# A change to a kernel

A Trainium2 kernel in raw Bass. Each change is traced through the code before it is run; then its result is given, and at the end why.

## The inputs

From the reference program:

~~~python
kernel_name = 'mk_seq_postln_d1_jaxref_r8_f6368e'
_drawn_inputs = setup_inputs
def setup_inputs(seed: int=0):
    np.random.seed(seed)
    _w = jnp.asarray
    def _L0_attn_setup():
        import jax, jax.numpy as jnp
        import numpy as np
        N_HEAD = 16
        N_EMBD = 128
        key = jax.random.key(seed)
        k1, k2 = jax.random.split(key)
        x = jax.random.normal(k1, (2, 256, N_EMBD), dtype=jnp.float32)
        w_qkv = jax.random.normal(k2, (N_EMBD, 3 * N_EMBD), dtype=jnp.float32) * N_EMBD ** (-0.5)
        return {'x': x, 'w_qkv': w_qkv}
    _L0_attn_in = _L0_attn_setup()
    def _L0_ffn_setup():
        import jax, jax.numpy as jnp
        import numpy as np
        DIM = 128
        HIDDEN = 384
        SCALE = 1.0 / 127.0
        def _dequant(w_int, dtype):
            return w_int.astype(dtype) * jnp.asarray(SCALE, dtype)
        key = jax.random.key(seed)
        k_x, k_g, k_u, k_d = jax.random.split(key, 4)
        x = jax.random.normal(k_x, (4, 256, DIM), dtype=jnp.float32)
        w_gate = jax.random.randint(k_g, (HIDDEN, DIM), -127, 128, dtype=jnp.int32)
        w_up = jax.random.randint(k_u, (HIDDEN, DIM), -127, 128, dtype=jnp.int32)
        w_down = jax.random.randint(k_d, (DIM, HIDDEN), -127, 128, dtype=jnp.int32)
        return {'x': x, 'w_gate': w_gate, 'w_up': w_up, 'w_down': w_down}
    _L0_ffn_in = _L0_ffn_setup()
    _d = {'L0_attn_x': _L0_attn_in['x'], 'L0_attn_w_qkv': _L0_attn_in['w_qkv'], 'L0_ffn_w_gate': _L0_ffn_in['w_gate'], 'L0_ffn_w_up': _L0_ffn_in['w_up'], 'L0_ffn_w_down': _L0_ffn_in['w_down']}
    _x0 = _d['L0_attn_x']
    _d['L0_attn_x'] = jax.random.normal(jax.random.fold_in(jax.random.key(seed), 1), (8, 512, 128), dtype=_x0.dtype)
    del _x0
    return _d
def setup_inputs(seed=0):
    import zlib
    import numpy as np
    out = dict(_drawn_inputs(seed))
    spreads = {}
    factors = {}
    for name, (base, spread) in spreads.items():
        noise = np.random.default_rng([zlib.crc32(name.encode()), seed]).standard_normal(out[name].shape)
        drawn = base * np.exp(spread * noise) if base else spread * noise
        out[name] = jnp.asarray(drawn.astype(out[name].dtype))
    for name, factor in factors.items():
        out[name] = (out[name] * factor).astype(out[name].dtype)
    return out
~~~

## The kernel

This version passes the check below.

~~~python
from contextlib import ExitStack
import concourse.bass as bass
from concourse import mybir
F32 = mybir.dt.float32
BF16 = mybir.dt.bfloat16
I32 = mybir.dt.int32
ALU = mybir.AluOpType
ACT = mybir.ActivationFunctionType
AX = mybir.AxisListType
P = 128
B, T, C = 8, 512, 128
H, D = 16, 8
HID = 384
NB = T // P
HG = 4
NG = H // HG
SLOTS = 5
UNITS = 2 * SLOTS
QG = T // 64
MX_BANKS = 9
PARTS = 3
TERMS = PARTS * PARTS
KQ = TERMS * D
BF16_ONES = (1 + 127 / 2 ** 16)
KZ = 96
KS = KZ + PARTS
NM_DMAS = 16 * PARTS * 2
LAG = 2
VW = 32
MASKED = -3.0e38
SM_SCALE = 1.0 / float(D) ** 0.5
W_SCALE = 1.0 / 127.0
EPS = 1e-5
HC = HID // P
def key_block_place(h, j):
    return ((h, 0), (HG + h, 0), (2 * HG + h // 2, 256 * (h % 2)), (HG + h, 384))[j]
def max_segments(bank):
    pair, n = bank // 4, bank % 4
    if bank == 2 * 4:
        return [(0, 3, 0), (1, 3, 256)]
    return [(pair, 7 - n, 0)] + ([(pair, n - 1, 64 * (8 - n))] if n else [])
def attention_ffn(nc, x, w_qkv, w_gate, w_up, w_down, out):
    ctx = ExitStack()
    with ctx:
        def sb(name, shape, dt):
            return ctx.enter_context(nc.sbuf_tensor(name, shape, dt))
        def sem(name):
            return ctx.enter_context(nc.semaphore(name))
        psum = ctx.enter_context(nc.psum_tensor("psum", [P, 8, 512], F32))
        st_ps = [psum[:, 0:2, :], psum[:, 2:4, :]]
        mx_ps = [psum[:, 4, :], psum[:, 5, :]]
        pv_ps = psum[:, 6, :]
        misc = psum[:, 7, :]
        identf = sb("identf", [P, P], F32)
        identb = sb("identb", [P, P], BF16)
        mask = sb("mask", [P, T], F32)
        wqkv = sb("wqkv", [P, 3 * C], F32)
        wraw = sb("wraw", [P, 3, HID], I32)
        wdeq = sb("wdeq", [P, 3, HID], F32)
        wT = sb("wT", [P, 3, HID], F32)
        xa = sb("xa", [P, NB, C], F32)
        xT = sb("xT", [P, T], F32)
        res = sb("res", [P, B * NB, C], F32)
        r1 = sb("r1", [P, T], F32)
        parts = sb("parts", [P, 2, PARTS, T], BF16)
        qx = [sb(f"qx{u}", [P, H, T], BF16) for u in range(2)]
        kx = [sb(f"kx{u}", [P, H, T], BF16) for u in range(2)]
        vx = [sb(f"vx{u}", [P, NB, H, VW], F32) for u in range(2)]
        negmax = [sb(f"negmax{u}", [P, HG // 2 * QG], F32) for u in range(2)]
        nm_rest = [sb(f"nm_rest{u}", [P, HG * NB], F32) for u in range(2)]
        nm_parts = sb("nm_parts", [P, P // (HG * NB), HG * NB], BF16)
        nm_T = sb("nm_T", [PARTS * HG * NB, P], BF16)
        pt = [sb(f"pt{u}", [P, UNITS, 512], F32) for u in range(2)]
        oT = sb("oT", [P, T], F32)
        rsum = sb("rsum", [P, NB * HG], F32)
        attn = sb("attn", [P, NB, H, D], F32)
        scr_q = [nc.dram_tensor(f"scr_q{u}", (H * D, TERMS, T), BF16, kind="Internal").ap() for u in range(2)]
        scr_k = [nc.dram_tensor(f"scr_k{u}", (H * D, TERMS, T), BF16, kind="Internal").ap() for u in range(2)]
        stats = sb("stats", [P, 2, NB, 6], F32)
        mv = sb("mv", [P, 2, NB, 2], F32)
        veps = sb("veps", [P, 2, NB], F32)
        rstd = sb("rstd", [P, 2, NB], F32)
        minus_half = sb("minus_half", [P, NB], F32)
        x1 = [sb(f"x1_{u}", [P, NB, C], F32) for u in range(2)]
        x1T = [sb(f"x1T{u}", [P, T], F32) for u in range(2)]
        sg = [sb(f"sg{u}", [P, T], F32) for u in range(2)]
        hid = sb("hid", [P, HC, T], F32)
        r2 = sb("r2", [P, NB, C], F32)
        yo = [sb(f"yo{u}", [P, NB, C], F32) for u in range(2)]
        x_in = sem("x_in")
        res_in = sem("res_in")
        w_in = sem("w_in")
        wff_in = sem("wff_in")
        const_made = sem("const_made")
        zeroed = sem("zeroed")
        v_zeroed = sem("v_zeroed")
        pool_gate = sem("pool_gate")
        dve_gate = sem("dve_gate")
        ones_made = sem("ones_made")
        v_ones = sem("v_ones")
        xt_made = sem("xt_made")
        q_made = sem("q_made")
        k_made = sem("k_made")
        v_made = sem("v_made")
        nm_turned = sem("nm_turned")
        xt_copied = sem("xt_copied")
        hi_made = sem("hi_made")
        rest_made = sem("rest_made")
        mid_made = sem("mid_made")
        lo_made = sem("lo_made")
        scr_written = sem("scr_written")
        qk_loaded = [[sem(f"qk_loaded{u}{g}") for g in range(NG)] for u in range(2)]
        v_copied = sem("v_copied")
        mx_full = sem("mx_full")
        mx_reduced = sem("mx_reduced")
        nm_hi = sem("nm_hi")
        nm_rst = sem("nm_rst")
        nm_mid = sem("nm_mid")
        nm_split = sem("nm_split")
        nm_copied = sem("nm_copied")
        nm_loaded = sem("nm_loaded")
        st_full = sem("st_full")
        exp_done = sem("exp_done")
        diag_done = sem("diag_done")
        pv_done = sem("pv_done")
        attn_made = sem("attn_made")
        res_made = sem("res_made")
        out_stored = [sem(f"out_stored{u}") for u in range(2)]
        ot_copied = sem("ot_copied")
        o_turned = sem("o_turned")
        rs_made = sem("rs_made")
        wff_deq = sem("wff_deq")
        wff_turned = sem("wff_turned")
        wff_copied = sem("wff_copied")
        st1_made = sem("st1_made")
        mv1_made = sem("mv1_made")
        ve1_made = sem("ve1_made")
        rstd1_made = sem("rstd1_made")
        x1_made = sem("x1_made")
        x1_turned = sem("x1_turned")
        x1t_copied = sem("x1t_copied")
        gate_full = sem("gate_full")
        up_full = sem("up_full")
        silu_done = sem("silu_done")
        hid_made = sem("hid_made")
        y_full = sem("y_full")
        r2_made = sem("r2_made")
        st2_made = sem("st2_made")
        mv2_made = sem("mv2_made")
        ve2_made = sem("ve2_made")
        rstd2_made = sem("rstd2_made")
        yo_made = sem("yo_made")
        x_v = x.rearrange("b (n p) c -> b p n c", p=P)
        out_v = out.rearrange("b (n p) c -> b p n c", p=P)
        def bodies(eng, body):
            with eng.Fori(0, (B - 2) // 2) as i:
                for u in range(2):
                    body(i, u, True, True)
            body((B - 2) // 2, 0, False, True)
            body((B - 2) // 2, 1, False, False)
        def fills(i, u, n):
            return i + (u + n // NG) // 2 + 1, (u + n // NG) % 2
        def whole_batches(eng, step):
            step(0, 0, True, False)
            with eng.Fori(0, (B - 4) // 2) as i:
                step(2 * i + 1, 1, False, False)
                step(2 * i + 2, 0, False, False)
            step(B - 3, 1, False, False)
            step(B - 2, 0, False, False)
            step(B - 1, 1, False, True)
        block = ctx.enter_context(nc.Block())
        @block.sync
        def _(sp):
            def load_x(b):
                sp.dma_start(xa[:], x_v[bass.ds(b, 1)].rearrange("a p n c -> (a p) n c")).then_inc(x_in, 16)
            def write_parts(b, u):
                sp.wait_ge(lo_made, 2 * b + 1)
                for t in range(PARTS):
                    sp.dma_start(scr_q[u][:, t::PARTS, :], parts[:, 0]).then_inc(scr_written, 16)
                sp.wait_ge(lo_made, 2 * b + 2)
                for t in range(PARTS):
                    sp.dma_start(scr_k[u][:, PARTS * t:PARTS * t + PARTS, :], parts[:, 1]).then_inc(scr_written, 16)
            def read_rows(b, u):
                sp.wait_ge(scr_written, 16 * 2 * PARTS * b + 16 * 2 * PARTS)
                for g in range(NG):
                    for dst, scr in ((qx[u], scr_q[u]), (kx[u], scr_k[u])):
                        src = scr[g * HG * D:(g + 1) * HG * D].rearrange("(h d) e t -> (d e) h t", h=HG)
                        sp.dma_start(dst[0:KQ, g * HG:(g + 1) * HG, :], src).then_inc(qk_loaded[u][g], 16)
            def load_negmax(m, u, g):
                sp.wait_ge(nm_copied, m + 1)
                for t in range(PARTS):
                    for f in range(2):
                        h = g * HG + 2 * f
                        sp.dma_start(qx[u][KZ + t:KZ + t + 1, h:h + 2, :].rearrange("p e (i q) -> p (e i) q", q=64),
                                     nm_T[t * 2 * QG:(t + 1) * 2 * QG, 64 * f:64 * f + 64]).then_inc(nm_loaded, 16)
            for u in range(2):
                sp.sem_inc(out_stored[u], 16)
            load_x(0)
            sp.dma_start(wqkv[:], w_qkv).then_inc(w_in, 16)
            sp.wait_ge(xt_made, 1)
            load_x(1)
            for n, w in enumerate((w_gate, w_up)):
                sp.dma_start(wraw[:, n, :].rearrange("p (c d) -> p c d", c=HC),
                             w.rearrange("(c p) d -> p c d", p=P)).then_inc(wff_in, 16)
            sp.dma_start(wraw[:, 2, :], w_down).then_inc(wff_in, 16)
            write_parts(0, 0)
            sp.wait_ge(zeroed, 3)
            sp.wait_ge(ones_made, 1)
            read_rows(0, 0)
            write_parts(1, 1)
            sp.wait_ge(zeroed, 4)
            sp.wait_ge(ones_made, 2)
            read_rows(1, 1)
            load_negmax(0, 0, 0)
            load_negmax(1, 0, 1)
            def body(i, u, prep, more):
                b = 2 * i + u
                if prep:
                    sp.wait_ge(xt_made, b + 2)
                    load_x(b + 2)
                x_b = x_v[bass.ds(b, 1)].rearrange("a p n c -> (a p) n c")
                sp.dma_start(res[:, bass.ds(NB * b, NB), :], x_b).then_inc(res_in, 16)
                for n in range(NG):
                    if more or n + 2 < NG:
                        load_negmax(NG * b + n + 2, fills(i, u, n + 2)[1], (n + 2) % NG)
                    if n == 2 and prep:
                        for g in range(NG):
                            sp.wait_ge(qk_loaded[u][g], 32 * fills(i, u, 0)[0])
                        write_parts(b + 2, u)
                if prep:
                    sp.wait_ge(st_full, SLOTS * NG * b + SLOTS * NG)
                    read_rows(b + 2, u)
            bodies(sp, body)
            with sp.Fori(0, B // 2) as i:
                for u in range(2):
                    sp.wait_ge(yo_made, NB * 2 * i + NB * (u + 1))
                    sp.dma_start(out_v[bass.ds(2 * i + u, 1)].rearrange("a p n c -> (a p) n c"),
                                 yo[u][:]).then_inc(out_stored[u], 16)
            for u in range(2):
                sp.wait_ge(out_stored[u], 16 + 16 * (B // 2))
        @block.tensor
        def _(pe):
            free = [None]
            def take_misc(then):
                if free[0] is not None:
                    pe.wait_ge(*free[0])
                free[0] = then
            def transposes4(dst, src):
                for n in range(NB):
                    last = pe.transpose(dst[:, P * n:P * n + P], src[:, P * n:P * n + P], identf[:])
                return last
            def turn_x(b):
                pe.wait_ge(x_in, 16 * b + 16)
                take_misc((xt_copied, b + 1))
                transposes4(misc, xa[:].rearrange("p n c -> p (n c)")).then_inc(xt_made, 1)
            def project_qk(b, n):
                pe.wait_ge(xt_copied, b + 1)
                take_misc((rest_made, 2 * b + n + 1))
                pe.matmul(misc, wqkv[:, C * n:C * n + C], xT[:], start=True, stop=True).then_inc((q_made, k_made)[n], 1)
            def project_v(b):
                pe.wait_ge(xt_copied, b + 1)
                take_misc((v_copied, b + 1))
                for n in range(NB):
                    last = pe.matmul(misc[:, C * n:C * n + C], xT[:, P * n:P * n + P], wqkv[:, 2 * C:3 * C],
                                     start=True, stop=True)
                last.then_inc(v_made, 1)
            def turn_negmax(m):
                pe.wait_ge(nm_split, m + 1)
                take_misc((nm_copied, m + 1))
                pe.transpose(misc[:, 0:P // 2].bitcast(BF16),
                             nm_parts[:].rearrange("p t c -> p (t c)"), identb[:]).then_inc(nm_turned, 1)
            def turn_out(G):
                pe.wait_ge(ot_copied, G + 2)
                take_misc((attn_made, G + 2))
                transposes4(misc, oT[:]).then_inc(o_turned, 1)
            def score_slot(G, u, g, s):
                if s == 0:
                    pe.wait_ge(nm_loaded, NM_DMAS * G + NM_DMAS)
                if not (isinstance(G, int) and G == 0 and s < 2):
                    pe.wait_ge(exp_done, SLOTS * G + s - 1)
                for bank in (2 * s, 2 * s + 1):
                    blocks = [(h, j) for h in range(HG) for j in range(NB) if key_block_place(h, j)[0] == bank]
                    for n, (h, j) in enumerate(blocks):
                        col, width = key_block_place(h, j)[1], T - P * j
                        last = pe.matmul(st_ps[(g * SLOTS + s) % 2][:, bank % 2, col:col + width],
                                         kx[u][0:KS, HG * g + h, P * j:P * j + P],
                                         qx[u][0:KS, HG * g + h, P * j:T], start=(n == 0),
                                         stop=(n == len(blocks) - 1), skip_group_check=True)
                last.then_inc(st_full, 1)
            def max_bank(M, u, g, filled, bank):
                if bank == 0:
                    pe.wait_ge(qk_loaded[u][g], 32 * filled)
                if not (isinstance(M, int) and MX_BANKS * M + bank < 2):
                    pe.wait_ge(mx_reduced, MX_BANKS * M + bank - 1)
                segments = max_segments(bank)
                for n, (pair, i, col) in enumerate(segments):
                    for f in range(2):
                        h, width = HG * g + pair + 2 * f, 64 * (i + 1)
                        last = pe.matmul(mx_ps[(MX_BANKS * g + bank) % 2][64 * f:64 * f + 64, col:col + width],
                                         qx[u][0:KZ, h, 64 * i:64 * i + 64], kx[u][0:KZ, h, 0:width],
                                         start=(n == 0), stop=(n == len(segments) - 1), skip_group_check=True)
                last.then_inc(mx_full, 1)
            def values(G, b, u, g, j):
                if j == 0:
                    pe.wait_ge(v_copied, b + 1)
                    pe.wait_ge(ot_copied, G + 1)
                pe.wait_ge(diag_done, NB * G + (1, 2, 4, 3)[j])
                if j == 0:
                    pe.wait_ge(exp_done, SLOTS * G + SLOTS)
                for h in range(HG):
                    bank, col = key_block_place(h, j)
                    last = pe.matmul(pv_ps[VW * h:VW * h + VW, P * j:T], vx[u][:, j, HG * g + h, :],
                                     pt[g % 2][:, bank, col:col + T - P * j], start=(j == 0), stop=(j == NB - 1),
                                     skip_group_check=True)
                if j == NB - 1:
                    last.then_inc(pv_done, 1)
            pe.sem_inc(pv_done, 1)
            pe.sem_inc(o_turned, 1)
            pe.wait_ge(const_made, 4)
            turn_x(0)
            pe.wait_ge(w_in, 16)
            project_qk(0, 0)
            project_qk(0, 1)
            project_v(0)
            turn_x(1)
            project_qk(1, 0)
            project_qk(1, 1)
            pe.wait_ge(wff_deq, 3)
            for n in range(3):
                take_misc((wff_copied, n + 1))
                for c in range(HC):
                    last = pe.transpose(misc[:, P * c:P * c + P], wdeq[:, n, P * c:P * c + P], identf[:])
                last.then_inc(wff_turned, 1)
            for M in range(LAG):
                for bank in range(MX_BANKS):
                    max_bank(M, 0, M, 1, bank)
                if M == 0:
                    turn_negmax(0)
            for s in range(SLOTS):
                score_slot(0, 0, 0, s)
                for bank in range(2 * s, min(2 * s + 2, MX_BANKS)):
                    max_bank(LAG, 0, LAG, 1, bank)
                if s == 1:
                    turn_negmax(1)
            free[0] = None
            def body(i, u, prep, more):
                b = 2 * i + u
                for n in range(NG if more else NG - 1):
                    G = NG * b + n + 1
                    for s in range(SLOTS):
                        score_slot(G, fills(i, u, n + 1)[1], (n + 1) % NG, s)
                        if more or n + 1 + LAG < NG:
                            filled, um = fills(i, u, n + 1 + LAG)
                            max_bank(G + LAG, um, (n + 1 + LAG) % NG, filled, 2 * s)
                        if s < NB:
                            values(G - 1, b, u, n, s)
                        if s == 0 and n == 2 and prep:
                            project_qk(b + 2, 0)
                        if s == 1 and (more or n + 2 < NG):
                            if n == 0:
                                pe.wait_ge(nm_copied, G + 1)
                                pe.wait_ge(attn_made, NG * b + 1)
                            turn_negmax(G + 1)
                        if s == 2:
                            if n == 0 and more:
                                project_v(b + 1)
                            if n == 1 and prep:
                                turn_x(b + 2)
                            if n == 2 and prep:
                                project_qk(b + 2, 1)
                        if (more or n + 1 + LAG < NG) and 2 * s + 1 < MX_BANKS:
                            max_bank(G + LAG, um, (n + 1 + LAG) % NG, filled, 2 * s + 1)
                        if s == SLOTS - 1:
                            turn_out(G - 1)
                free[0] = None
            bodies(pe, body)
            for j in range(NB):
                values(NG * B - 1, B - 1, 1, NG - 1, j)
            pe.wait_ge(attn_made, NG * B)
            turn_out(NG * B - 1)
            def turn_x1(c, u):
                pe.wait_ge(x1_made, NB * c + NB)
                if not (isinstance(c, int) and c == 0):
                    pe.wait_ge(x1t_copied, c)
                transposes4(psum[:, 0, :], x1[u][:].rearrange("p n c -> p (n c)")).then_inc(x1_turned, 1)
            def ffn(c, u, first, last_one):
                pe.wait_ge(x1t_copied, c + 1)
                for m in range(HC):
                    k = HC * u + m
                    if not (first and m < 2):
                        pe.wait_ge(silu_done, HC * c + m - 1)
                        pe.wait_ge(hid_made, HC * c + m - 1)
                    pe.matmul(psum[:, 1 + k % 2, :], wT[:, 0, P * m:P * m + P], x1T[u][:],
                              start=True, stop=True).then_inc(gate_full, 1)
                    pe.matmul(psum[:, 3 + k % 2, :], wT[:, 1, P * m:P * m + P], x1T[u][:],
                              start=True, stop=True).then_inc(up_full, 1)
                if not last_one:
                    turn_x1(c + 1, 1 - u)
                if not first:
                    pe.wait_ge(r2_made, c)
                for m in range(HC):
                    pe.wait_ge(hid_made, HC * c + m + 1)
                    for n in range(NB):
                        last = pe.matmul(psum[:, 5, C * n:C * n + C], hid[:, m, P * n:P * n + P],
                                         wT[:, 2, P * m:P * m + P], start=(m == 0 and n == 0),
                                         stop=(m == HC - 1 and n == NB - 1), skip_group_check=True)
                last.then_inc(y_full, 1)
            pe.wait_ge(wff_copied, 3)
            turn_x1(0, 0)
            whole_batches(pe, ffn)
        @block.scalar
        def _(act):
            copy = ACT.Copy
            def copy_xt(b):
                act.wait_ge(xt_made, b + 1)
                if not (isinstance(b, int) and b == 0):
                    act.wait_ge(k_made, b)
                    act.wait_ge(v_made, b)
                act.activation(xT[:], misc, copy).then_inc(xt_copied, 1)
            def first_part(b, n):
                act.wait_ge((q_made, k_made)[n], b + 1)
                if not (isinstance(b, int) and b == 0):
                    act.wait_ge(scr_written, 16 * 2 * PARTS * b)
                act.activation(parts[:, n, 0, :], misc, copy).then_inc(hi_made, 1)
            def copy_v(b, u):
                act.wait_ge(v_made, b + 1)
                if not (isinstance(b, int) and b < 2):
                    act.wait_ge(pv_done, NG * b - NG + 1)
                act.activation(vx[u][:, :, :, 0:D], misc.rearrange("p (n h d) -> p n h d", n=NB, h=H),
                               copy).then_inc(v_copied, 1)
            def exp_slot(G, g, s):
                act.wait_ge(st_full, SLOTS * G + s + 1)
                if s == 0 and not (isinstance(G, int) and G < 2):
                    act.wait_ge(pv_done, G)
                act.activation(pt[g % 2][:, 2 * s:2 * s + 2, :], st_ps[(g * SLOTS + s) % 2], ACT.Exp,
                               scale=SM_SCALE).then_inc(exp_done, 1)
            def copy_negmax(m):
                act.wait_ge(nm_turned, m + 1)
                if not (isinstance(m, int) and m == 0):
                    act.wait_ge(nm_loaded, NM_DMAS * m)
                act.activation(nm_T[:], misc[0:PARTS * HG * NB, 0:P // 2].bitcast(BF16), copy).then_inc(nm_copied, 1)
            def copy_out(G):
                act.wait_ge(pv_done, G + 2)
                act.wait_ge(o_turned, G + 1)
                act.activation(oT[:], pv_ps, copy).then_inc(ot_copied, 1)
            act.sem_inc(ot_copied, 1)
            copy_xt(0)
            first_part(0, 0)
            first_part(0, 1)
            act.wait_ge(v_ones, 2)
            copy_v(0, 0)
            copy_xt(1)
            first_part(1, 0)
            first_part(1, 1)
            for n in range(3):
                act.wait_ge(wff_turned, n + 1)
                act.activation(wT[:, n, :], misc[:, 0:HID], copy).then_inc(wff_copied, 1)
            copy_negmax(0)
            for s in range(SLOTS):
                exp_slot(0, 0, s)
                if s == 1:
                    copy_negmax(1)
            def body(i, u, prep, more):
                b = 2 * i + u
                for n in range(NG if more else NG - 1):
                    G = NG * b + n + 1
                    for s in range(SLOTS):
                        exp_slot(G, (n + 1) % NG, s)
                        if s == 0 and n == 2 and prep:
                            first_part(b + 2, 0)
                        if s == 1 and (more or n + 2 < NG):
                            copy_negmax(G + 1)
                        if s == 2:
                            if n == 0 and more:
                                copy_v(b + 1, 1 - u)
                            if n == 1 and prep:
                                copy_xt(b + 2)
                            if n == 2 and prep:
                                first_part(b + 2, 1)
                        if s == 3:
                            copy_out(G - 1)
            bodies(act, body)
            copy_out(NG * B - 1)
            def copy_x1t(c, u):
                act.wait_ge(x1_turned, c + 1)
                if not (isinstance(c, int) and c < 2):
                    act.wait_ge(up_full, HC * c - HC)
                act.activation(x1T[u][:], psum[:, 0, :], copy).then_inc(x1t_copied, 1)
            def ffn(c, u, first, last_one):
                for m in range(HC):
                    k = HC * u + m
                    act.wait_ge(gate_full, HC * c + m + 1)
                    if not (first and m < 2):
                        act.wait_ge(hid_made, HC * c + m - 1)
                    act.activation(sg[k % 2][:], psum[:, 1 + k % 2, :], ACT.Silu).then_inc(silu_done, 1)
                if not last_one:
                    copy_x1t(c + 1, 1 - u)
            copy_x1t(0, 0)
            whole_batches(act, ffn)
        @block.vector
        def _(dve):
            def rest(b, n):
                dve.wait_ge(hi_made, 2 * b + n + 1)
                if not (isinstance(b, int) and b == 0 and n == 0):
                    dve.wait_ge(lo_made, 2 * b + n)
                dve.tensor_tensor(r1[:], misc, parts[:, n, 0, :], ALU.subtract).then_inc(rest_made, 1)
            def reduce_bank(M, g, bank):
                if bank == 0 and not (isinstance(M, int) and M < 2):
                    dve.wait_ge(nm_split, M - 1)
                dve.wait_ge(mx_full, MX_BANKS * M + bank + 1)
                dve.sem_inc(dve_gate, 1)
                for pair, i, col in max_segments(bank):
                    width = 64 * (i + 1)
                    seg = mx_ps[(MX_BANKS * g + bank) % 2][:, col:col + width]
                    last = dve.tensor_tensor_reduce(seg, seg, mask[:, T - width:T], -1.0, -MASKED, ALU.add, ALU.min,
                                                    negmax[g % 2][:, QG * pair + i:QG * pair + i + 1])
                last.then_inc(mx_reduced, 1)
            def normalise(G, g):
                dve.wait_ge(o_turned, G + 2)
                turned = misc.rearrange("p (r w) -> p r w", w=VW)
                dve.reciprocal(rsum[:], turned[:, :, D]).then_inc(rs_made, 1)
                if g == 0 and not (isinstance(G, int) and G == 0):
                    dve.wait_ge(res_made, res_count(G) + 1)
                dve.wait_ge(rs_made, G + 1)
                dve.tensor_tensor(attn[:, :, HG * g:HG * g + HG, :],
                                  misc.rearrange("p (n h w) -> p n h w", n=NB, h=HG)[:, :, :, 0:D],
                                  rsum[:].rearrange("p (n h) -> p n h", n=NB).unsqueeze(3)
                                  .to_broadcast([P, NB, HG, D]), ALU.mult).then_inc(attn_made, 1)
            batch = [0]
            def res_count(G):
                return batch[0]
            dve.sem_inc(attn_made, 1)
            def make_ones(u):
                dve.memset(kx[u][64:P].bitcast(F32), BF16_ONES).then_inc(ones_made, 1)
            def split_qk(b, n):
                rest(b, n)
                dve.wait_ge(rest_made, 2 * b + n + 1)
                dve.tensor_scalar(parts[:, n, 1, :], r1[:], 1.0, 0.0, ALU.mult, ALU.add).then_inc(mid_made, 1)
                dve.wait_ge(mid_made, 2 * b + n + 1)
                dve.tensor_tensor(parts[:, n, 2, :], r1[:], parts[:, n, 1, :], ALU.subtract).then_inc(lo_made, 1)
            make_ones(0)
            for n in range(2):
                split_qk(0, n)
            for u in range(2):
                dve.wait_ge(v_zeroed, u + 1)
                dve.memset(vx[u][:, :, :, D:D + 1], 1.0).then_inc(v_ones, 1)
            for n in range(2):
                split_qk(1, n)
            make_ones(1)
            dve.wait_ge(const_made, 4)
            for M in range(LAG):
                for bank in range(MX_BANKS):
                    reduce_bank(M, M, bank)
            for bank in range(MX_BANKS):
                reduce_bank(LAG, LAG, bank)
            def body(i, u, prep, more):
                b = 2 * i + u
                batch[0] = b
                for n in range(NG if more else NG - 1):
                    G = NG * b + n + 1
                    for s in range(SLOTS):
                        if more or n + 1 + LAG < NG:
                            for bank in range(2 * s, min(2 * s + 2, MX_BANKS)):
                                reduce_bank(G + LAG, (n + 1 + LAG) % NG, bank)
                        if n == 2 and prep and s in (0, 2):
                            rest(b + 2, s // 2)
                    normalise(G - 1, n)
            bodies(dve, body)
            def norm_stats(src, k, st_made, mv_made, count):
                for n in range(NB):
                    dve.bn_stats(stats[:, k, n, :], src(n)).then_inc(st_made, 1)
                dve.wait_ge(st_made, count)
                dve.sem_inc(dve_gate, 1)
                for n in range(NB):
                    dve.bn_aggr(mv[:, k, n, :], stats[:, k, n, :]).then_inc(mv_made, 1)
            def stats1(c):
                dve.wait_ge(res_made, c + 2)
                if not (isinstance(c, int) and c == 0):
                    dve.wait_ge(ve1_made, c)
                    dve.wait_ge(x1_made, NB * c)
                norm_stats(lambda n: res[:, bass.ds(NB * c + n, 1), :].rearrange("p a c -> p (a c)"), 0, st1_made,
                           mv1_made, NB * c + NB)
            def norm1(c, u):
                dve.wait_ge(rstd1_made, c + 1)
                if not (isinstance(c, int) and c < 2):
                    dve.wait_ge(x1_turned, c - 1)
                    dve.wait_ge(r2_made, c - 1)
                for n in range(NB):
                    dve.tensor_scalar(x1[u][:, n, :], res[:, bass.ds(NB * c + n, 1), :].rearrange("p a c -> p (a c)"),
                                      mv[:, 0, n, 0:1], rstd[:, 0, n:n + 1], ALU.subtract, ALU.mult).then_inc(x1_made, 1)
            def ffn(c, u, first, last_one):
                for m in range(HC):
                    k = HC * u + m
                    dve.wait_ge(silu_done, HC * c + m + 1)
                    dve.wait_ge(up_full, HC * c + m + 1)
                    if not first and m == 0:
                        dve.wait_ge(y_full, c)
                    dve.tensor_tensor(hid[:, m, :], psum[:, 3 + k % 2, :], sg[k % 2][:], ALU.mult).then_inc(hid_made, 1)
                    if m == 0 and not last_one:
                        norm1(c + 1, 1 - u)
                if not (last_one or isinstance(c, int) and c == B - 2):
                    stats1(c + 2)
                dve.wait_ge(y_full, c + 1)
                if not first:
                    dve.wait_ge(yo_made, NB * c)
                dve.tensor_tensor(r2[:].rearrange("p n c -> p (n c)"), psum[:, 5, :],
                                  x1[u][:].rearrange("p n c -> p (n c)"), ALU.add).then_inc(r2_made, 1)
                dve.wait_ge(r2_made, c + 1)
                norm_stats(lambda n: r2[:, n, :], 1, st2_made, mv2_made, NB * c + NB)
            stats1(0)
            norm1(0, 0)
            stats1(1)
            normalise(NG * B - 1, NG - 1)
            whole_batches(dve, ffn)
        @block.gpsimd
        def _(pool):
            pool.sem_inc(res_made, 1)
            pool.memset(identf[:], 0.0).then_inc(zeroed, 1)
            pool.memset(mask[:], 0.0).then_inc(zeroed, 1)
            pool.wait_ge(zeroed, 2)
            pool.affine_select(out=identf[:], in_=identf[:], pattern=[[-1, P]], compare_op=ALU.not_equal, fill=1.0,
                               base=0, channel_multiplier=1).then_inc(const_made, 1)
            for f in range(2):
                tri = mask[64 * f:64 * f + 64, T - 64:T]
                pool.wait_ge(const_made, 1 + f)
                pool.affine_select(out=tri, in_=tri, pattern=[[-1, 64]], compare_op=ALU.is_ge, fill=MASKED,
                                   base=0, channel_multiplier=1).then_inc(const_made, 1)
            pool.wait_ge(const_made, 3)
            pool.tensor_scalar(identb[:], identf[:], 1.0, 0.0, ALU.mult, ALU.add).then_inc(const_made, 1)
            for u in range(2):
                if u == 1:
                    pool.wait_ge(zeroed, 3)
                pool.memset(vx[u][:], 0.0).then_inc(v_zeroed, 1)
                pool.wait_ge(v_zeroed, u + 1)
                pool.memset(qx[u][64:KZ].bitcast(F32), 0.0).then_inc(zeroed, 1)
            pool.wait_ge(zeroed, 4)
            pool.memset(minus_half[:], -0.5).then_inc(v_zeroed, 1)
            pool.memset(nm_parts[:], 0.0).then_inc(v_zeroed, 1)
            pool.wait_ge(v_zeroed, 4)
            def split_qk(b, n):
                pool.wait_ge(rest_made, 2 * b + n + 1)
                pool.sem_inc(pool_gate, 1)
                pool.tensor_scalar(parts[:, n, 1, :], r1[:], 1.0, 0.0, ALU.mult, ALU.add).then_inc(mid_made, 1)
                pool.wait_ge(mid_made, 2 * b + n + 1)
                pool.tensor_tensor(parts[:, n, 2, :], r1[:], parts[:, n, 1, :], ALU.subtract).then_inc(lo_made, 1)
            def split_negmax(M, g):
                nm = negmax[g % 2][:]
                pool.wait_ge(mx_reduced, MX_BANKS * M + MX_BANKS)
                if not (isinstance(M, int) and M == 0):
                    pool.wait_ge(nm_turned, M)
                pool.sem_inc(pool_gate, 1)
                pool.tensor_scalar(nm_parts[:, 0, :], nm, 1.0, 0.0, ALU.mult, ALU.add).then_inc(nm_hi, 1)
                pool.wait_ge(nm_hi, M + 1)
                pool.tensor_tensor(nm_rest[g % 2][:], nm, nm_parts[:, 0, :], ALU.subtract).then_inc(nm_rst, 1)
                pool.wait_ge(nm_rst, M + 1)
                pool.sem_inc(pool_gate, 1)
                pool.tensor_scalar(nm_parts[:, 1, :], nm_rest[g % 2][:], 1.0, 0.0, ALU.mult, ALU.add).then_inc(nm_mid, 1)
                pool.wait_ge(nm_mid, M + 1)
                pool.tensor_tensor(nm_parts[:, 2, :], nm_rest[g % 2][:], nm_parts[:, 1, :],
                                   ALU.subtract).then_inc(nm_split, 1)
            def clear_diagonal(G, g, s):
                for j in {1: (0,), 3: (1, 3), 4: (2,)}[s]:
                    bank, col = key_block_place(0, j)
                    step = 256 if j == 2 else 512
                    blocks = (pt[g % 2][:].rearrange("p b q -> p (b q)")[:, 512 * bank:512 * bank + HG * step]
                              .rearrange("p (h q) -> p h q", h=HG)[:, :, col:col + P])
                    pool.wait_ge(exp_done, SLOTS * G + s + 1)
                    pool.sem_inc(pool_gate, 1)
                    pool.affine_select(out=blocks, in_=blocks, pattern=[[0, HG], [1, P]], compare_op=ALU.is_ge,
                                       fill=0.0, base=0, channel_multiplier=-1).then_inc(diag_done, 1)
            def add_attention(b):
                pool.wait_ge(res_in, 16 * b + 16)
                pool.wait_ge(attn_made, NG * b + NG + 1)
                x_b = res[:, bass.ds(NB * b, NB), :]
                pool.tensor_tensor(x_b, x_b, attn[:].rearrange("p n h d -> p n (h d)"), ALU.add).then_inc(res_made, 1)
            pool.wait_ge(wff_in, 48)
            for n in range(3):
                pool.tensor_scalar(wdeq[:, n, :], wraw[:, n, :], W_SCALE, 0.0, ALU.mult, ALU.add).then_inc(wff_deq, 1)
            split_negmax(0, 0)
            split_negmax(1, 1)
            clear_diagonal(0, 0, 1)
            clear_diagonal(0, 0, 3)
            clear_diagonal(0, 0, 4)
            split_negmax(2, 0)
            def body(i, u, prep, more):
                b = 2 * i + u
                for n in range(NG if more else NG - 1):
                    G = NG * b + n + 1
                    if n == 2 and prep:
                        split_qk(b + 2, 0)
                    clear_diagonal(G, (n + 1) % NG, 1)
                    clear_diagonal(G, (n + 1) % NG, 3)
                    if n == 2 and prep:
                        split_qk(b + 2, 1)
                    clear_diagonal(G, (n + 1) % NG, 4)
                    if more or n + 1 + LAG < NG:
                        split_negmax(G + LAG, (n + 1 + LAG) % NG)
                if more:
                    add_attention(b)
            bodies(pool, body)
            def inverse_deviation(c, k, mv_made, ve_made, rstd_made):
                pool.wait_ge(mv_made, NB * c + NB)
                pool.sem_inc(pool_gate, 1)
                pool.tensor_scalar(veps[:, k, :], mv[:, k, :, 1], 1.0, EPS, ALU.mult, ALU.add).then_inc(ve_made, 1)
                pool.wait_ge(ve_made, c + 1)
                pool.tensor_tensor(rstd[:, k, :], veps[:, k, :], minus_half[:], ALU.pow).then_inc(rstd_made, 1)
            def norm2(c, u):
                pool.wait_ge(rstd2_made, c + 1)
                if not (isinstance(c, int) and c < 2):
                    pool.wait_ge(out_stored[u], 8 * (c - u) + 16)
                pool.sem_inc(pool_gate, 1)
                for n in range(NB):
                    pool.tensor_scalar(yo[u][:, n, :], r2[:, n, :], mv[:, 1, n, 0:1], rstd[:, 1, n:n + 1],
                                       ALU.subtract, ALU.mult).then_inc(yo_made, 1)
            def ffn(c, u, first, last_one):
                if not (last_one or isinstance(c, int) and c == B - 2):
                    inverse_deviation(c + 2, 0, mv1_made, ve1_made, rstd1_made)
                inverse_deviation(c, 1, mv2_made, ve2_made, rstd2_made)
                norm2(c, u)
            inverse_deviation(0, 0, mv1_made, ve1_made, rstd1_made)
            inverse_deviation(1, 0, mv1_made, ve1_made, rstd1_made)
            add_attention(B - 1)
            whole_batches(pool, ffn)
_INS = ["L0_attn_x", "L0_attn_w_qkv", "L0_ffn_w_gate", "L0_ffn_w_up", "L0_ffn_w_down"]
def kernel(**inputs):
    import numpy as np
    import concourse.bacc as bacc
    from concourse.bass_utils import run_bass_kernel_spmd
    nc = bacc.Bacc("TRN2", target_bir_lowering=False, num_devices=1)
    arrays, args = {}, []
    for name in _INS:
        a = np.ascontiguousarray(inputs[name])
        arrays[name] = a
        args.append(nc.dram_tensor(name, a.shape, mybir.dt.from_np(a.dtype), kind="ExternalInput").ap())
    out = nc.dram_tensor("out", (B, T, C), F32, kind="ExternalOutput").ap()
    attention_ffn(nc, *args, out)
    return run_bass_kernel_spmd(nc, [arrays], core_ids=[0]).results[0]["out"]
~~~

## The check

Each version is built for the chip and then run in the instruction-level simulator with its race detector on. The run must end, and the outputs must be finite and agree with the reference within bounds. A version can fail by a data race, a semaphore race, a deadlock, NaN or inf, wrong values, a read of memory that it has not written, or a refusal by the build. The simulator fills memory that was never written with NaN and refuses most reads of bytes that still belong to an earlier tile. The race detector takes semaphore waits and drains, with what follows from them, as order. Queue order serves between TensorE's matmuls and transposes, except in the row-tile case below; on another engine it does not order a compute instruction's write after an earlier compute instruction's read, whatever the distance. It also counts as data races, when nothing orders them, two engines on one PSUM bank and 32-partition quadrant, reads included; two matmuls from different row tiles of one tiling mode into one bank and quadrant; and two Pool instructions in which different Q7 cores both read or both write the same 16 partitions, the cores being counted from each operand's start partition. A wait on an engine's compute instruction covers its earlier compute instructions. Most reads of SBUF or PSUM bytes last written under another tensor's name are refused, padding included.

## Change 1, to the kernel above

~~~diff
--- before.py
+++ after.py
@@ -24,7 +24,7 @@
 BF16_ONES = (1 + 127 / 2 ** 16)
 KZ = 96
 KS = KZ + PARTS
-NM_DMAS = 16 * PARTS * 2
+NM_DMAS = 16 * 2
 LAG = 2
 VW = 32
 MASKED = -3.0e38
@@ -188,11 +188,11 @@
                         sp.dma_start(dst[0:KQ, g * HG:(g + 1) * HG, :], src).then_inc(qk_loaded[u][g], 16)
             def load_negmax(m, u, g):
                 sp.wait_ge(nm_copied, m + 1)
-                for t in range(PARTS):
-                    for f in range(2):
-                        h = g * HG + 2 * f
-                        sp.dma_start(qx[u][KZ + t:KZ + t + 1, h:h + 2, :].rearrange("p e (i q) -> p (e i) q", q=64),
-                                     nm_T[t * 2 * QG:(t + 1) * 2 * QG, 64 * f:64 * f + 64]).then_inc(nm_loaded, 16)
+                for f in range(2):
+                    h = g * HG + 2 * f
+                    sp.dma_start(qx[u][KZ:KS, h:h + 2, :].rearrange("p e (i q) -> p (e i) q", q=64),
+                                 nm_T[:, 64 * f:64 * f + 64].rearrange("(t r) q -> t r q", t=PARTS)
+                                 ).then_inc(nm_loaded, 16)
             for u in range(2):
                 sp.sem_inc(out_stored[u], 16)
             load_x(0)
@@ -354,20 +354,18 @@
                             max_bank(G + LAG, um, (n + 1 + LAG) % NG, filled, 2 * s)
                         if s < NB:
                             values(G - 1, b, u, n, s)
-                        if s == 0 and n == 2 and prep:
-                            project_qk(b + 2, 0)
-                        if s == 1 and (more or n + 2 < NG):
+                        if s == 0 and (more or n + 2 < NG):
                             if n == 0:
                                 pe.wait_ge(nm_copied, G + 1)
                                 pe.wait_ge(attn_made, NG * b + 1)
                             turn_negmax(G + 1)
-                        if s == 2:
+                        if s == 1:
                             if n == 0 and more:
                                 project_v(b + 1)
                             if n == 1 and prep:
                                 turn_x(b + 2)
-                            if n == 2 and prep:
-                                project_qk(b + 2, 1)
+                        if s in (1, 3) and n == 2 and prep:
+                            project_qk(b + 2, s // 2)
                         if (more or n + 1 + LAG < NG) and 2 * s + 1 < MX_BANKS:
                             max_bank(G + LAG, um, (n + 1 + LAG) % NG, filled, 2 * s + 1)
                         if s == SLOTS - 1:
@@ -466,17 +464,15 @@
                     G = NG * b + n + 1
                     for s in range(SLOTS):
                         exp_slot(G, (n + 1) % NG, s)
-                        if s == 0 and n == 2 and prep:
-                            first_part(b + 2, 0)
-                        if s == 1 and (more or n + 2 < NG):
+                        if s == 0 and (more or n + 2 < NG):
                             copy_negmax(G + 1)
-                        if s == 2:
+                        if s == 1:
                             if n == 0 and more:
                                 copy_v(b + 1, 1 - u)
                             if n == 1 and prep:
                                 copy_xt(b + 2)
-                            if n == 2 and prep:
-                                first_part(b + 2, 1)
+                        if s in (1, 3) and n == 2 and prep:
+                            first_part(b + 2, s // 2)
                         if s == 3:
                             copy_out(G - 1)
             bodies(act, body)
@@ -562,7 +558,7 @@
                         if more or n + 1 + LAG < NG:
                             for bank in range(2 * s, min(2 * s + 2, MX_BANKS)):
                                 reduce_bank(G + LAG, (n + 1 + LAG) % NG, bank)
-                        if n == 2 and prep and s in (0, 2):
+                        if n == 2 and prep and s in (1, 3):
                             rest(b + 2, s // 2)
                     normalise(G - 1, n)
             bodies(dve, body)
@@ -680,21 +676,21 @@
             split_negmax(1, 1)
             clear_diagonal(0, 0, 1)
             clear_diagonal(0, 0, 3)
+            split_negmax(2, 0)
             clear_diagonal(0, 0, 4)
-            split_negmax(2, 0)
             def body(i, u, prep, more):
                 b = 2 * i + u
                 for n in range(NG if more else NG - 1):
                     G = NG * b + n + 1
+                    clear_diagonal(G, (n + 1) % NG, 1)
                     if n == 2 and prep:
                         split_qk(b + 2, 0)
-                    clear_diagonal(G, (n + 1) % NG, 1)
                     clear_diagonal(G, (n + 1) % NG, 3)
                     if n == 2 and prep:
                         split_qk(b + 2, 1)
-                    clear_diagonal(G, (n + 1) % NG, 4)
                     if more or n + 1 + LAG < NG:
                         split_negmax(G + LAG, (n + 1 + LAG) % NG)
+                    clear_diagonal(G, (n + 1) % NG, 4)
                 if more:
                     add_attention(b)
             bodies(pool, body)
~~~

### Trace

1. The hunks in order.
   - `NM_DMAS` goes from 96 to 32, the unit of every `nm_loaded` wait.
   - `load_negmax` issues two DMAs instead of six. The destination is `qx[u][KZ:KS, h:h+2, :]` and the source is all 48 rows of `nm_T`, split by `"(t r) q -> t r q"`.
   - TensorE: `turn_negmax` moves from s=1 to s=0, `project_v` and `turn_x` from s=2 to s=1, and `project_qk` from s=0,2 to s=1,3. All use `misc` (bank 7).
   - ScalarE: `copy_negmax`, `copy_v`, `copy_xt` and `first_part` move the same way.
   - VectorE: `rest` moves to s=1,3.
   - Pool: `split_negmax` moves ahead of `clear_diagonal(...,4)`, and `split_qk(b+2,0)` after `clear_diagonal(...,1)`.

2. Semaphore arithmetic of `nm_loaded`. Each load now gives 2 × 16 = 32. `score_slot` waits `32G+32` and `copy_negmax(m)` waits `32m`. Can load m+1 fill load m's count? It waits `nm_copied >= m+2`, set by `copy_negmax(m+1)`, which itself waits `32(m+1)`. Loads of different m never overlap, so the new constant agrees everywhere.

3. Order of `misc` users. In one PE iteration the order is `turn_negmax` (s=0), then one projection or turn (s=1, for n=2 also s=3), then `turn_out` (s=4). ScalarE reads in the same order, with `copy_out` reading bank 6 only.
   - For n=0, `free[0]` is None at the body start. The explicit waits sit in front of `turn_negmax`, which is now still the first user: `nm_copied >= G+1` and `attn_made >= 4b+1`.
   - First trip b=0, G=1: `nm_copied >= 2` covers `turn_negmax(1)` of the prologue, and `attn_made >= 1` is met by the initial increment.
   - Middle trip b=3, G=13: the last `misc` reader is `normalise(11)`, whose increment makes `attn_made` 13, the value awaited.
   - Last batch: `more or n + 2 < NG` keeps n=0 and n=1, alike on PE and ScalarE.

   The bank has a waited handover at each step.

4. Does the earlier `turn_negmax(G+1)` stall for ever? It waits `nm_split >= G+2`, from Pool's `split_negmax(G+1)` in iteration G-1. That needs all nine banks of `max_bank(G+1)`, issued in PE iteration G-1, and `nm_turned >= G+1`, from s=0 of the same iteration. Both precede the wait. In the prologue, `split_negmax(2,0)` needs `mx_reduced >= 27`. The last bank is issued at s=4, behind scores that need only `exp_done`, so no Pool step is awaited there.

5. Pool's new order against `values`. `values(G-1, j=2)` at s=2 waits all four diagonals of G-1. `clear_diagonal(G-1,4)` follows `split_negmax(G+1)`, whose inputs are complete from PE iteration G-1. Diagonals still come as j=0, 1, 3, 2, matching `(1, 2, 4, 3)[j]`. No cycle appears.

6. The n=2 iteration, with b=0, G=3, preparing batch 2.
   - PE s=1 issues `project_qk(2,0)` after `nm_copied` reaches 5. ScalarE's `first_part(2,0)` follows `exp_slot(3,1)`. VectorE's `rest(2,0)` follows banks 2 and 3; PE issues bank 3 after the projection without needing `rest`.
   - Pool clears slot 1, then splits part 0, raising `lo_made` to 5.
   - At s=3 `project_qk(2,1)` waits `rest_made >= 5`. `rest(2,1)` waits `hi_made >= 6` and `lo_made >= 5`, and comes after banks 6 and 7. Bank 7 is issued after the projection and waits only `mx_reduced` through bank 5.
   - `turn_out` then waits `rest_made >= 6`, which arrives.

   `r1` and `parts` keep their waits (`lo_made`, `scr_written`), so nothing is overwritten early.

7. Moved `project_v` and `turn_x`. `copy_xt(b+2)` waits `k_made` and `v_made >= b+2`, so the old `xT` has been consumed. `copy_v(b+1)` waits `pv_done >= 4b+1`, which covers `values(4b-1)`, the last reader of `vx[1-u]`. SP issues `load_x(b+2)` at the top of body b, before `turn_x(b+2)` needs it. SP blocks in `write_parts` only after loading `m=4b+4`, which suffices for the scores of the next group. These close.

8. The new DMA operands. The destination has partitions 96 to 98, then 16 groups of 64 contiguous values, so its partitions step in dim 0 only. The source `nm_T[:, 64 * f:64 * f + 64]` is [48, 64]; the split gives [3, 16, 64] with t stepping 16 partitions and r stepping one partition. Is that legal on the SBUF side? The Trainium skill's DMA page warns about exactly this shape of pattern: a non-leading dim that steps whole partitions builds and runs, but the DGE takes the partition from dim 0 only and applies later steps within that partition's row. The removed code had 16 source partitions in its leading dim, so it did not have this form.

9. Following that reading through the first call, `load_negmax(0, 0, 0)`. One row of `nm_T` is 128 bf16, 256 bytes. For t=0, r=0 reads partition 0 correctly. At r=1 the address is 256 bytes further in partition 0, past the end of `nm_T`; r=15 is 3840 bytes on. The next allocation is `pt[0]`, 20 KiB per partition. Who has written `pt[0]` then? Only `exp_slot(0,0,0)`, after `st_full >= 1`, hence after `nm_loaded >= 32`, hence after this DMA. The bytes are unwritten on every schedule.

10. Could the two outer source dims be merged into one of 48 partitions before lowering? They are mergeable in address (16 rows × 3), but the destination is [3, 16, 64], and the merging code is not printed. A flat reading of the pattern would deliver the right rows and the right result. The printed lines do not show either; the skill says the pattern is not honoured as written.

11. Weighing. The reordering closes on every count, and the semaphore constant is consistent. The riskiest access is the split source of `nm_T`, and no printed line makes its second dim partition-safe. The likeliest failure is a read outside `nm_T` into `pt[0]` before it is written, met at the first load. A race with later `exp_slot` writes, or NaN in the scores, would only follow. A pass remains quite possible if the pattern is resolved flat. The forecast is a refused read of unwritten memory.

Verdict before the run: it reads memory that it has not written, or goes out of bounds (chance of passing: 45 in 100).

### Result

The version was refused by the build.

~~~text
AssertionError: Cannot rearrange SBTensorHandle or PSumTensorHandle across different partitions
  line 732, in kernel: attention_ffn(nc, *args, out)
  line 172, in attention_ffn: @block.sync
  line 214, in _: load_negmax(0, 0, 0)
  line 194, in load_negmax: nm_T[:, 64 * f:64 * f + 64].rearrange("(t r) q -> t r q", t=PARTS)
~~~

## Trying a fix

Step 8 found the fault: line 194's rearrange splits nm_T's 48 partitions into t=3 and r=16, which the AssertionError forbids, so load_negmax(0, 0, 0) never builds. Each source needs its 16 partitions as one leading dimension, hence six DMAs; NM_DMAS must then count 16 * PARTS * 2 once again.

~~~diff
--- before.py
+++ after.py
@@ -25,5 +25,5 @@
 KZ = 96
 KS = KZ + PARTS
-NM_DMAS = 16 * 2
+NM_DMAS = 16 * PARTS * 2
 LAG = 2
 VW = 32
@@ -189,9 +189,9 @@
             def load_negmax(m, u, g):
                 sp.wait_ge(nm_copied, m + 1)
-                for f in range(2):
-                    h = g * HG + 2 * f
-                    sp.dma_start(qx[u][KZ:KS, h:h + 2, :].rearrange("p e (i q) -> p (e i) q", q=64),
-                                 nm_T[:, 64 * f:64 * f + 64].rearrange("(t r) q -> t r q", t=PARTS)
-                                 ).then_inc(nm_loaded, 16)
+                for t in range(PARTS):
+                    for f in range(2):
+                        h = g * HG + 2 * f
+                        sp.dma_start(qx[u][KZ + t:KZ + t + 1, h:h + 2, :].rearrange("p e (i q) -> p (e i) q", q=64),
+                                     nm_T[t * 2 * QG:(t + 1) * 2 * QG, 64 * f:64 * f + 64]).then_inc(nm_loaded, 16)
             for u in range(2):
                 sp.sem_inc(out_stored[u], 16)
~~~

Every source is now a plain slice of 16 partitions, the form that built before, and six increments of 16 match the 96 in score_slot and copy_negmax. The reordered misc users and Pool steps stay and meet the simulator for the first time. Their handovers and the split_negmax order close when recounted, so the remaining risk is a missed wait in that reordering; a pass is likely. Chance of passing: 86 in 100.

The patched version passed the check.

The pass confirms that the split view stopped the build and that the reordering of steps 3 to 7 holds in the simulator (the patched version was not run on a chip). The patch cures the fault but gives up the whole DMA fold, `NM_DMAS` included. "hence six DMAs" is too strong: the message refuses the split alone. "Step 8 found the fault" is too strong as well: step 8 named the line, but expected the view to build.

## Why change 1 failed

The deciding rule is the builder's, stated in its own message: a rearrange of an SBUF or PSUM tensor may not go across partitions, as the split of `nm_T`'s 48 rows does. It is asserted while the Python is traced, before this `dma_start` is called. Before the change, the loop over t cut `nm_T` with a plain slice, and the destination's "p e (i q) -> p (e i) q" left p alone.

On a chip. The build refuses this version, so no program exists and nothing reaches a chip.

The trace in hindsight. Step 8 picked the right line and the partition-stepping dim, then took from the DMA page that such a pattern "builds and runs". Step 9 followed it into `pt[0]` as a read of unwritten bytes. Neither asked whether `.rearrange` would make such a view of an SBUF handle at all; the page describes a pattern already built. Step 11 inherits the error: its forecast of a refused read needs a built program, and none was built.

The printed code gave a hint, not proof. Other SBUF and PSUM rearranges, such as `"p n c -> p (n c)"`, keep p alone in front; splits of a leading axis stood only on DRAM, as in `"(h d) e t -> (d e) h t"`. Step 10 also left a flat reading of the split open, which the builder does not offer here.

The reordering argued in steps 3 to 7 stands in the patched version. One reason in step 4 is false, though its conclusion holds: before the last prologue bank, TensorE does await Pool, through `nm_loaded` in `score_slot(0, 0, 0, 0)` and `nm_split >= 2` in `turn_negmax(1)`. Both rest on `split_negmax(0, 0)` and `split_negmax(1, 1)`, which Pool runs before `split_negmax(2, 0)`, so no cycle forms. The count of 32 in step 2 went with the fold.

To carry over. When a change rearranges an SBUF or PSUM tensor, for a DMA or for an engine, check that the view does not go across partitions: here the builder refused a split of the partition axis, before any question of how the DMA would address it.
